# A change to a kernel

A Trainium2 kernel in Tile for eight cores. Each change is traced through the code before it is run; then its result is given, and at the end why.

## The reference

~~~python
import numpy as np
import jax
import jax.numpy as jnp
def _softmax(x, axis=-1):
    return jax.nn.softmax(x, axis=axis)
def _gelu(x):
    return jax.nn.gelu(x, approximate=True)
def _silu(x):
    return jax.nn.silu(x)
def _sigmoid(x):
    return jax.nn.sigmoid(x)
def _layernorm(x, axis=-1, eps=1e-5):
    m = jnp.mean(x, axis=axis, keepdims=True)
    v = jnp.var(x, axis=axis, keepdims=True)
    return (x - m) / jnp.sqrt(v + eps)
def _scatter_add(tgt, idx, src, axis=0):
    return tgt.at[idx].add(src)
def _segment_sum(src, seg, n):
    return jax.ops.segment_sum(src, seg, n)
kernel_name = 'mk_conv_seq_d2_conv_nchw256_8c8d96'
def setup_float32(seed: int = 0):
    np.random.seed(seed)
    _w = jnp.asarray
    def _rec_inputs():
        import jax
        import jax.numpy as jnp
        _gk = jax.random.key(0)
        x = -0.0002928 + 1 * jax.random.normal(jax.random.fold_in(_gk, 1), (4, 256, 64, 64), jnp.float32)
        return x
    x = _rec_inputs()
    def _L0_conv_setup():
        import jax, jax.numpy as jnp
        import numpy as np
        from jax import lax
        B, C, H, W = (4, 256, 64, 64)
        DN = ('NCHW', 'OIHW', 'NCHW')
        key = jax.random.key(0)
        k1, k2, k3, k4, k5 = jax.random.split(key, 5)
        x = jax.random.normal(k1, (B, C, H, W), dtype=jnp.float32)
        w1 = jax.random.normal(k2, (128, C, 7, 7), dtype=jnp.float32) * 0.02
        b1 = jax.random.normal(k3, (128,), dtype=jnp.float32) * 0.02
        w2 = jax.random.normal(k4, (49, 128, 1, 1), dtype=jnp.float32) * 0.02
        b2 = jax.random.normal(k5, (49,), dtype=jnp.float32) * 0.02
        return {'x': x, 'w1': w1, 'b1': b1, 'w2': w2, 'b2': b2}
    _L0_conv_all = _L0_conv_setup()
    _L0_conv_in = {k: v for k, v in _L0_conv_all.items() if k in ('w1', 'b1', 'w2', 'b2', )}
    del _L0_conv_all
    def _L1_conv_setup():
        import jax, jax.numpy as jnp
        import numpy as np
        EPS = 1e-05
        def _conv(x, w, stride=1, pad=0):
            return jax.lax.conv_general_dilated(x, w, window_strides=(stride, stride), padding=[(pad, pad), (pad, pad)], dimension_numbers=('NCHW', 'OIHW', 'NCHW'))
        def _bn_train(x, gamma, beta):
            mean = x.mean(axis=(0, 2, 3), keepdims=True)
            var = x.var(axis=(0, 2, 3), keepdims=True)
            xn = (x - mean) * jax.lax.rsqrt(var + EPS)
            return gamma[None, :, None, None] * xn + beta[None, :, None, None]
        key = jax.random.key(0)
        ks = jax.random.split(key, 4)
        N, Cin, H, W = (32, 256, 56, 56)
        mid = 64
        return {'x': jax.random.normal(ks[0], (N, Cin, H, W), jnp.float32), 'w1': jax.random.normal(ks[1], (mid, Cin, 1, 1), jnp.float32), 'g1': jnp.ones((mid,), jnp.float32), 'b1': jnp.zeros((mid,), jnp.float32), 'w2': jax.random.normal(ks[2], (mid, mid, 3, 3), jnp.float32), 'g2': jnp.ones((mid,), jnp.float32), 'b2': jnp.zeros((mid,), jnp.float32), 'w3': jax.random.normal(ks[3], (4 * mid, mid, 1, 1), jnp.float32), 'g3': jnp.ones((4 * mid,), jnp.float32), 'b3': jnp.zeros((4 * mid,), jnp.float32)}
    _L1_conv_all = _L1_conv_setup()
    _L1_conv_in = {k: v for k, v in _L1_conv_all.items() if k in ('w1', 'g1', 'b1', 'w2', 'g2', 'b2', 'w3', 'g3', 'b3', )}
    del _L1_conv_all
    return {
        "x": x,
        "L0_conv_w1": _L0_conv_in["w1"],
        "L0_conv_b1": _L0_conv_in["b1"],
        "L0_conv_w2": _L0_conv_in["w2"],
        "L0_conv_b2": _L0_conv_in["b2"],
        "L1_conv_w1": _L1_conv_in["w1"],
        "L1_conv_g1": _L1_conv_in["g1"],
        "L1_conv_b1": _L1_conv_in["b1"],
        "L1_conv_w2": _L1_conv_in["w2"],
        "L1_conv_g2": _L1_conv_in["g2"],
        "L1_conv_b2": _L1_conv_in["b2"],
        "L1_conv_w3": _L1_conv_in["w3"],
        "L1_conv_g3": _L1_conv_in["g3"],
        "L1_conv_b3": _L1_conv_in["b3"],
    }
def reference_float32(x, L0_conv_w1, L0_conv_b1, L0_conv_w2, L0_conv_b2, L1_conv_w1, L1_conv_g1, L1_conv_b1, L1_conv_w2, L1_conv_g2, L1_conv_b2, L1_conv_w3, L1_conv_g3, L1_conv_b3):
    import jax
    import jax.numpy as jnp
    def _L0_conv_ref(x, w1, b1, w2, b2):
        import jax, jax.numpy as jnp
        import numpy as np
        from jax import lax
        B, C, H, W = (4, 256, 64, 64)
        DN = ('NCHW', 'OIHW', 'NCHW')
        k = lax.conv_general_dilated(x, w1, window_strides=(1, 1), padding=[(6, 6), (6, 6)], rhs_dilation=(2, 2), dimension_numbers=DN) + b1[None, :, None, None]
        k = lax.conv_general_dilated(k, w2, window_strides=(1, 1), padding=[(0, 0), (0, 0)], dimension_numbers=DN) + b2[None, :, None, None]
        attn = jax.nn.softmax(k, axis=1)
        xp = jnp.pad(x, ((0, 0), (0, 0), (6, 6), (6, 6)))
        shifts = jnp.stack([xp[:, :, 2 * u:2 * u + x.shape[2], 2 * v:2 * v + x.shape[3]] for u in range(7) for v in range(7)], axis=1)
        return jnp.einsum('bkchw,bkhw->bchw', shifts, attn)
    def _L1_conv_ref(x, w1, g1, b1, w2, g2, b2, w3, g3, b3):
        import jax, jax.numpy as jnp
        import numpy as np
        EPS = 1e-05
        def _conv(x, w, stride=1, pad=0):
            return jax.lax.conv_general_dilated(x, w, window_strides=(stride, stride), padding=[(pad, pad), (pad, pad)], dimension_numbers=('NCHW', 'OIHW', 'NCHW'))
        def _bn_train(x, gamma, beta):
            mean = x.mean(axis=(0, 2, 3), keepdims=True)
            var = x.var(axis=(0, 2, 3), keepdims=True)
            xn = (x - mean) * jax.lax.rsqrt(var + EPS)
            return gamma[None, :, None, None] * xn + beta[None, :, None, None]
        residual = x
        h = jax.nn.relu(_bn_train(_conv(x, w1, 1, 0), g1, b1))
        h = jax.nn.relu(_bn_train(_conv(h, w2, 1, 1), g2, b2))
        h = _bn_train(_conv(h, w3, 1, 0), g3, b3)
        return jax.nn.relu(h + residual)
    def _gn(v, G=32, eps=1e-5):
        B_, C_, H_, W_ = v.shape
        g = v.reshape(B_, G, C_ // G, H_, W_)
        m = jnp.mean(g, axis=(2, 3, 4), keepdims=True)
        s = jnp.var(g, axis=(2, 3, 4), keepdims=True)
        return ((g - m) / jnp.sqrt(s + eps)).reshape(v.shape)
    def _ln_c(v, eps=1e-6):
        m = jnp.mean(v, axis=1, keepdims=True)
        s = jnp.var(v, axis=1, keepdims=True)
        return (v - m) / jnp.sqrt(s + eps)
    def _ln_t(v, eps=1e-5):
        m = jnp.mean(v, axis=-1, keepdims=True)
        s = jnp.var(v, axis=-1, keepdims=True)
        return (v - m) / jnp.sqrt(s + eps)
    def _to_tokens(v):
        B_, C_, H_, W_ = v.shape
        return v.reshape(B_, C_, H_ * W_).transpose(0, 2, 1)
    def _from_tokens(t, like):
        B_, C_, H_, W_ = like.shape
        return t.transpose(0, 2, 1).reshape(B_, C_, H_, W_)
    x = _L0_conv_ref(x, L0_conv_w1, L0_conv_b1, L0_conv_w2, L0_conv_b2)
    x = _L1_conv_ref(x, L1_conv_w1, L1_conv_g1, L1_conv_b1, L1_conv_w2, L1_conv_g2, L1_conv_b2, L1_conv_w3, L1_conv_g3, L1_conv_b3)
    return x
_drawn_inputs = setup_float32
def setup_float32(seed=0):
    import zlib
    import numpy as np
    out = dict(_drawn_inputs(seed))
    spreads = {'L1_conv_g1': (1.0, 0.2),
     'L1_conv_b1': (0.0, 0.1),
     'L1_conv_g2': (1.0, 0.2),
     'L1_conv_b2': (0.0, 0.1),
     'L1_conv_g3': (1.0, 0.2),
     'L1_conv_b3': (0.0, 0.1)}
    factors = {'L0_conv_b1': 8.0}
    for name, (base, spread) in spreads.items():
        noise = np.random.default_rng([zlib.crc32(name.encode()), seed]).standard_normal(out[name].shape)
        drawn = base * np.exp(spread * noise) if base else spread * noise
        out[name] = jnp.asarray(drawn.astype(out[name].dtype))
    for name, factor in factors.items():
        out[name] = (out[name] * factor).astype(out[name].dtype)
    return out
def setup_inputs():
    return {k: jnp.asarray(v).astype(jnp.bfloat16) for k, v in setup_float32(0).items()}
def reference(**inputs):
    out = reference_float32(**{k: v.astype(jnp.float32) for k, v in inputs.items()})
    return jax.tree.map(lambda v: v.astype(jnp.bfloat16), out)
~~~

## The kernel

This version passes the check below. Parts that the changes do not touch are left out, as marked.

~~~python
from contextlib import ExitStack
import ml_dtypes
import numpy as np
from concourse import bass, mybir
from concourse.kernels.custom_comms.operand import get_peer_info
from concourse.libnrt import ArmIdentity
BF = mybir.dt.bfloat16
F32 = mybir.dt.float32
ALU = mybir.AluOpType
ACT = mybir.ActivationFunctionType
ET = mybir.EngineType
AX = mybir.AxisListType
EPS = 1e-5
PAIRS = [((1, 1), (1, 2)), ((2, 1), (2, 2)), ((1, 3), (2, 3)), ((3, 1), (3, 2)), ((3, 3),)]
NT = {1: 4, 2: 4, 3: 3}
# ... lines 16 to 24 left out
def _consts():
    bf = ml_dtypes.bfloat16
    ident = np.eye(128, dtype=np.float32)
    zsel = np.zeros((128, 8, 15, 32), np.float32)
    for u in range(7):
        for v in range(7):
            for s in range(8):
                for wi in range(32):
                    if (wi - s + 3) % 8 == v:
                        zsel[u * 7 + v, s, u + 4, wi] = 1
    mask = np.zeros((128, 2, 16), np.float32)
    for q in range(128):
        for fw in range(2):
            for wl in range(16):
                mask[q, fw, wl] = abs(q % 32 - (2 * wl + fw)) <= 3
# ... lines 40 to 43 left out
        fold[64 + k, BOT, k] = 1
    cb = np.concatenate([ident, mask.reshape(128, 32), fold.reshape(128, 147)], 1).astype(bf)
    f2 = np.tile(np.eye(64, dtype=np.float32), (2, 2))
    selp = np.zeros((128, 3), np.float32)
    for r in range(8):
        selp[2 * r, 0], selp[2 * r, 1], selp[2 * r + 1, 2] = 1 / 16, -1 / 16, 1 / 16
    sel3 = np.zeros((128, 6), np.float32)
    for r in range(8):
        for m in range(2):
            sel3[4 * r + 2 * m, m] = 1 / 8
            sel3[4 * r + 2 * m, 2 + m] = -1 / 8
            sel3[4 * r + 2 * m + 1, 4 + m] = 1 / 8
    cf = np.concatenate([ident, f2, selp, sel3], 1).astype(np.float32)
# ... lines 57 to 63 stand in the diff
    es = ExitStack()
    cb_np, cf_np, z_np, hm_np = _consts()
    cb_d = nc.inline_tensor(cb_np, name="cbf")
    cf_d = nc.inline_tensor(cf_np, name="cf32")
    z_d = nc.inline_tensor(z_np, name="zsel")
    hm_d = nc.inline_tensor(hm_np, name="hmask")
    by_logical = {ArmIdentity(k, n=128).logical: ArmIdentity(k, n=128) for k in range(128)}
    pid = nc.partition_id()
    half = pid % 2
    pp = es.enter_context(tc.sbuf_pool(name="persist", bufs=1))
    R = [pp.tile([128, 8, 1024], BF, name=f"recv{k}") for k in range(4)]
    ev = [pp.tile([16 if i < 2 else 32, 128], F32, name=f"every{i}") for i in range(3)]
    halo = pp.tile([128, 64], F32, name="halo")
    cc = es.enter_context(
        tc.collective(
            replica_groups=[list(range(8))],
            shared_outs=[t[:] for t in (*R, *ev, halo)],
            sems=8,
        )
    )
# ... lines 84 to 90 stand in the diff
    fold = cb[:, 160:307].rearrange("p (a b) -> p a b", a=3)
    identf, foldf, selp, sel3 = cf[:, 0:128], cf[:, 128:256], cf[:, 256:259], cf[:, 259:265]
    xT = pp.tile([128, 4, 6, 256], BF, name="xT")
    w2T = pp.tile([128, 64], BF, name="w2T")
    w2Tp = pp.tile([128, 128], BF, name="w2Tp")
# ... lines 96 to 101 stand in the diff
    dp = es.enter_context(tc.sbuf_pool(name="dpool", bufs=1))
    ps = es.enter_context(tc.psum_pool(name="ps", bufs=1))
    psB = es.enter_context(tc.psum_pool(name="psB", bufs=3))
    def bank(name, dt=F32):
        return psB.tile([128, 512 if dt == F32 else 1024], dt, name=name, tag="b")
    acc = [ps.tile([128, 512], F32, name=f"acc{k}", tag=f"acc{k}") for k in range(5)]
    early_cm = tc.sbuf_pool(name="early", bufs=1)
    ep = early_cm.__enter__()
# ... lines 110 to 194 stand in the diff
        g32 = wp.tile([128, 3, 3, 64], BF, name="G32")
        g22 = wp.tile([128, 3, 3, 64], BF, name="G22")
        for mu in range(4):
            nc.vector.tensor_tensor(g12[:, mu], wv[:, 2 * mu, 0:6:2], wv[:, 2 * mu, 1:6:2], ALU.add)
        for mu in range(3):
            nc.vector.tensor_tensor(wu2[:, mu], wv[:, 2 * mu], wv[:, 2 * mu + 1], ALU.add)
        for mu in range(3):
            nc.vector.tensor_tensor(g22[:, mu], wu2[:, mu, 0:6:2], wu2[:, mu, 1:6:2], ALU.add)
        for mu in range(3):
            nc.vector.tensor_tensor(
                g32[:, mu], wv[:, 2 * mu + 1, 0:6:2], wv[:, 2 * mu + 1, 1:6:2], ALU.add
            )
        def g(a, b, mu, mv):
            if a == 2:
                if mu == 3:
                    return g(1, b, 3, mv)
                if b == 2:
                    return g22[:, mu, mv] if mv < 3 else wu2[:, mu, 6]
                return wu2[:, mu, 2 * mv + (b == 3)]
            u = 2 * mu + (a == 3)
            if b == 2:
                if mv == 3:
                    return wv[:, u, 6]
                return (g12 if a == 1 else g32)[:, mu, mv]
            return wv[:, u, 2 * mv + (b == 3)]
        W[m] = g
    D = {}
    def transform(m):
        xm = xr[:, m].rearrange("p (i f) w -> p i f w", f=4)
        nc.scalar.copy(ra[1][:, :, :, 6:70], xm[:, :, 2:4, :])
        nc.vector.tensor_tensor(ra[0][:, :, :, 6:70], xm[:, :, 0:2, :], xm[:, :, 2:4, :], ALU.subtract)
        nc.vector.tensor_tensor(
            ra[2][:, 0:10, :, 6:70], xm[:, 1:11, 0:2, :], xm[:, 0:10, 2:4, :], ALU.subtract
        )
        for prod in [p for pr in PAIRS for p in pr]:
            a, b = prod
            d = dp.tile([128, 11, 4, 19], BF, name=f"D{a}{b}")
            n = 11 if a < 3 else 10
            src = ra[a - 1][:, 0:n].rearrange("p i h w -> p (i h) w").rearrange("p g (j f) -> p g f j", f=4)
            dst = d[:, 0:n].rearrange("p i (h w) j -> p (i h) w j", h=2)
            def tap(off, src=src, cnt=19):
                return src[:, :, off % 4 : off % 4 + 2, off // 4 : off // 4 + cnt]
            if b == 2:
                nc.scalar.copy(dst, tap(2))
            elif b == 1:
                nc.vector.tensor_tensor(dst, tap(0), tap(2), ALU.subtract)
            else:
                nc.vector.tensor_tensor(dst[:, :, :, 0:18], tap(4, cnt=18), tap(2, cnt=18), ALU.subtract)
            D[a, b] = d
    def make_xT(m):
        xm = xr[:, m].rearrange("p (r h) (w f) -> p r h f w", h=2, f=2)
        xcv = xc[:].rearrange("p (h f) r w -> p h f r w", h=2)
        for h in range(2):
            nc.gpsimd.tensor_copy(
                xcv[:, h, :, 1:23, :].rearrange("p f r w -> p r f w"), xm[:, :, h, :, :]
            )
        for c in range(4):
            b = bank("pxT", BF)
            for k in range(6):
                nc.tensor.transpose(
                    b[:, k * 128 : k * 128 + 128],
                    xc[:, c, 4 * k : 4 * k + 4, :].rearrange("p r w -> p (r w)"),
                    ident,
                )
            dst = xT[:, c, :, m * 128 : m * 128 + 128]
            src = b[:, 0:768].rearrange("p (k c) -> p k c", k=6)
            if c % 2:
# ... lines 262 to 277 stand in the diff
            seq = []
            for i in range(max(len(s0), len(s1))):
                seq += s0[i : i + 1] + s1[i : i + 1]
        else:
            s = [(pr[0], mu, mv) for mu in range(3) for mv in range(3)]
            seq = [(i % 2, p, mu, mv) for i, (p, mu, mv) in enumerate(s)]
# ... lines 284 to 289 stand in the diff
                D[a, b][:, mu : mu + 8, :, mv : mv + 16],
                start=(m == 0 and h not in seen),
                stop=(m == 1 and i == last[h]),
            )
# ... lines 294 to 305 stand in the diff
        nc.tensor.transpose(pw1[:, m * 64 : m * 64 + 64], w1c[:, m * 128 : m * 128 + 128], ident[0:64, 0:64])
    nc.scalar.copy(w1cT[:].rearrange("p m o -> p (m o)"), pw1[:, 0:128])
    w2d = ep.tile([64, 9, 2, 64], BF, name="w2d")
    for h in range(2):
        nc.gpsimd.tensor_copy(w2d[:, :, h, :], w2c[:].rearrange("o i t -> o t i"))
    pw2 = bank("pw2c", BF)
    for t in range(9):
        nc.tensor.transpose(
            pw2[:, t * 64 : t * 64 + 64], w2d[:, t].rearrange("o h i -> o (h i)"), ident[0:64, 0:64]
        )
    tv = pw2[:, 0:576].rearrange("p (y x o) -> p y x o", y=3, x=3)
    nc.vector.tensor_copy(WB[0:64, 0, :, 0:64], tv[0:64, 1])
    nc.vector.tensor_copy(WB[0:64, 0, :, 64:128], tv[0:64, 0])
    nc.vector.tensor_copy(WB[0:64, 1, :, 64:128], tv[0:64, 2])
    nc.vector.tensor_copy(WB[64:128, 0, :, 0:64], tv[64:128, 0])
    nc.vector.tensor_copy(WB[64:128, 1, :, 0:64], tv[64:128, 2])
    nc.vector.tensor_copy(WB[64:128, 1, :, 64:128], tv[64:128, 1])
    w3d = ep.tile([128, 2, 2, 64], BF, name="w3d")
    for h in range(2):
        nc.gpsimd.tensor_copy(w3d[:, :, h, :], w3c[:])
    pw3 = bank("pw3c", BF)
    for m in range(2):
        nc.tensor.transpose(
# ... lines 329 to 340 stand in the diff
        if k == 1:
            nc.scalar.activation(p[:], acc[k][:], ACT.Identity, bias=bcol[:])
# ... lines 343 to 349 stand in the diff
            for i, (k, f) in enumerate(lst):
                nc.tensor.matmul(
                    L[:, t * 49 : t * 49 + 49],
                    P[k][:, t * 128 : t * 128 + 128],
                    fold[:, f],
                    start=(t == 0 and i == 0),
                    stop=(i == len(lst) - 1),
                    skip_group_check=True,
                )
        Lv = L[:, 0:196].rearrange("p (t k) -> p t k", t=4)
        mx = lp.tile([128, 4], F32, name="mx", bufs=2)
        nc.vector.reduce_max(mx[:], Lv, axis=AX.X)
        e = lp.tile([128, 4, 49], F32, name="e", bufs=2)
        nc.vector.tensor_tensor(e[:], Lv, mx[:].unsqueeze(2).to_broadcast([128, 4, 49]), ALU.subtract)
        nc.scalar.activation(e[:], e[:], ACT.Exp)
        sm = lp.tile([128, 4], F32, name="sm", bufs=2)
        nc.vector.tensor_reduce(sm[:], e[:], axis=AX.X, op=ALU.add)
# ... lines 367 to 372 stand in the diff
        aT = lp.tile([49, 8, 4, 16], BF, name="aT", bufs=2)
        nc.scalar.copy(aT[:].rearrange("p a b c -> p (a b c)"), pt[0:49, 0:512])
        for b in range(3):
            rhs_ok = [rh for rh in range(2) if (2 * rh + fh, b) not in ((0, 2), (3, 0))]
            G = bank("G")
            Gv = G[:].rearrange("p (r t c j s) -> p r t c j s", r=2, t=4, c=4, j=4)
            av = aT[:].rearrange("p (t r) c (j s) -> p r t c s j", r=2, s=4)
            for rh in rhs_ok:
                r = 2 * rh + fh
                for s4 in range(4):
                    s = 2 * s4 + fw
                    ri = 4 * (b - 1) - r + 7
                    nc.tensor.matmul(
                        Gv[:, rh, :, :, :, s4],
                        zs[0:49, s, ri : ri + 4, :].rearrange("p a b -> p (a b)"),
                        av[:, rh, :, :, s4, :],
                        start=True,
                        stop=True,
                        skip_group_check=True,
                    )
            r0, r1 = rhs_ok[0], rhs_ok[-1] + 1
            n = (r1 - r0) * 16
            nc.vector.tensor_tensor(
                A[fh][:, b, r0:r1].rearrange("p r t c (w f) -> p f (r t c) w", f=2)[:, fw],
                G[:, r0 * 256 : r1 * 256].rearrange("p (g w) -> p g w", w=16),
# ... lines 398 to 407 stand in the diff
                bv = b[:].rearrange("p (t r h w f) -> p t h f r w", t=2, r=2, h=2, f=2)
                first = True
                for t2 in range(2):
                    t = tp * 2 + t2
                    for c in range(4):
                        for db in (1, 0, 2):
                            rs = slice(0, 2)
                            if (fh, db) == (0, 2):
                                rs = slice(1, 2)
                            if (fh, db) == (1, 0):
                                rs = slice(0, 1)
                            nc.tensor.matmul(
                                bv[:, t2, c // 2, c % 2, rs, :],
                                xT[:, c, t + db, m * 128 : m * 128 + 128],
                                A[fh][:, db, rs, t, c, :],
                                start=first,
                                stop=(db == 2),
                                skip_group_check=True,
                            )
                            first = False
                dst = Y[:, m].rearrange("p (g f) w -> p g (f w)", f=4)[
                    :, 4 * tp : 4 * tp + 4, 128 * fh : 128 * fh + 128
                ]
                src = b[:].rearrange("p (g w) -> p g w", g=4)
                if tp == 0:
# ... lines 433 to 462 stand in the diff
        pr = bank(f"prow{i}")
        nc.tensor.matmul(pr[0:ncol, 0:128], st[:, 0:ncol], fold_m, start=True, stop=True)
        row = small(ncol, 128, f"row{i}")
        nc.vector.tensor_copy(row[:], pr[0:ncol, 0:128])
        inc = cc.remote_dma_broadcast_einops(
            ev[i][:], row[:], remote_sem=sem_st[i], repeat="R s f -> S (R s) f"
        )
        return inc
    def bn_local(i, tiles):
        bs = lp.tile([128, len(tiles), 6], F32, name=f"bs{i}")
        for j, t in enumerate(tiles):
            nc.vector.bn_stats(bs[:, j], t)
        st = small(128, 2, f"st{i}")
        nc.vector.bn_aggr(st[:], bs[:].rearrange("p a b -> p (a b)"))
        nc.vector.scalar_tensor_tensor(st[:, 1:2], st[:, 0:1], st[:, 0:1], st[:, 1:2], ALU.mult, ALU.add)
        return st
    def bn_affine(i):
        pg = bank(f"pg{i}")
        nc.tensor.matmul(pg[:, 0:3], ev[i][:], selp[0:16, :], start=True, stop=True)
        v = small(128, 1, f"v{i}")
        sc = small(128, 1, f"sc{i}")
        bi = small(128, 1, f"bi{i}")
        nc.vector.tensor_scalar(v[:], pg[:, 1:2], pg[:, 0:1], pg[:, 2:3], ALU.mult, ALU.add)
        nc.vector.tensor_scalar(v[:], v[:], 0.0, EPS, ALU.max, ALU.add)
        nc.vector.reciprocal(v[:], v[:])
        nc.scalar.sqrt(v[:], v[:])
        nc.vector.tensor_tensor(sc[:], v[:], gb[:, 2 * i : 2 * i + 1], ALU.mult)
# ... lines 490 to 498 stand in the diff
        info = get_peer_info(arm.pa, peer.pa)
        cc.remote_dma(
            halo[:],
            edge[:],
            remote_sem=sem_halo,
            pid=info.peer_pid,
            routing_id=info.peer_routing_id,
            dma_engine_mask=info.peer_dma_mask,
        )
    cc.wait_inc(sem_st[0], inc0, acquire=[ev[0][:]])
    cc.wait_inc(sem_halo, 16, acquire=[halo[:]])
    sc, bi = bn_affine(0)
# ... lines 511 to 534 stand in the diff
        n = 0
        for bl in range(2):
            for dx in range(3):
                nc.tensor.matmul(
                    c2[:],
                    WB[:, bl, dx, :],
                    S[:, 8 * jh + bl : 8 * jh + bl + 8, dx : dx + 64],
                    start=(n == 0),
                    stop=(n == 5),
                )
                n += 1
        C2.append(c2)
    st = bn_local(1, [c[:] for c in C2])
    inc1 = stats_exchange(1, st, 2, foldf)
# ... lines 549 to 583 stand in the diff
    nc.tensor.matmul(pg[:, 0:6], ev[2][:], sel3[0:32, :], start=True, stop=True)
    g3 = small(128, 6, "g3")
    nc.vector.tensor_copy(g3[:], pg[:, 0:6])
    v3 = small(128, 2, "v3")
    sc3 = small(128, 2, "sc3")
    bi3 = small(128, 2, "bi3")
    nc.vector.tensor_tensor(v3[:], g3[:, 0:2], g3[:, 2:4], ALU.mult)
    nc.vector.tensor_tensor(v3[:], v3[:], g3[:, 4:6], ALU.add)
    nc.vector.tensor_scalar(v3[:], v3[:], 0.0, EPS, ALU.max, ALU.add)
    nc.vector.reciprocal(v3[:], v3[:])
    nc.scalar.sqrt(v3[:], v3[:])
# ... lines 595 to 630 stand in the diff
                    for i in range(1, 8)
                )
                cc.wait_inc(sem_r[k], n, acquire=[R[k][:]])
# ... lines 634 to 647 stand in the diff
                    dma_engine_mask=info.peer_dma_mask,
                )
    es.close()
~~~

## The check

Each version is built for the chip and then run in the instruction-level simulator with its race detector on. The run must end, and the outputs must be finite and agree with the reference within bounds. A version can fail by a data race, a semaphore race, a deadlock, NaN or inf, wrong values, a read of memory that it has not written, or a refusal by the build. The simulator fills memory that was never written with NaN and refuses most reads of bytes that still belong to an earlier tile. Tile gives a tile its slot at its first write; tiles of one tag take their slots in the order in which the code first writes them, while other ready work may be reordered; a deadlock over slots is found when the kernel is built.

## Change 1, to the kernel above

~~~diff
--- before.py
+++ after.py
@@ -57,7 +57,7 @@
     hm = np.zeros((2, 128), np.float32)
     hm[0, :64] = 1
     hm[1, 64:] = 1
-    return cb, cf, zsel.reshape(128, -1).astype(bf), hm
+    return cb, cf, zsel[:49].reshape(49, -1).astype(bf), hm
 def kernel(tc, ins, outs):
     nc = tc.nc
     out = outs[0]
@@ -84,7 +84,7 @@
     sem_st, sem_halo, sem_r = cc.sems[0:3], cc.sems[3], cc.sems[4:8]
     cb = pp.tile([128, 128 + 32 + 147], BF, name="cb")
     cf = pp.tile([128, 256 + 9], F32, name="cf")
-    zs = pp.tile([128, 8, 15, 32], BF, name="zs")
+    zs = pp.tile([49, 8, 15, 32], BF, name="zs")
     hmask = pp.tile([128, 1], F32, name="hmask_t")
     ident = cb[:, 0:128]
     mask = cb[:, 128:160].rearrange("p (a b) -> p a b", a=2)
@@ -96,6 +96,7 @@
     bcol = pp.tile([128, 1], F32, name="bcol")
     w1cT = pp.tile([128, 2, 64], BF, name="w1cT")
     w3T = pp.tile([128, 256], BF, name="w3T")
+    w3z = pp.tile([128, 2, 256], BF, name="w3z")
     WB = pp.tile([128, 2, 3, 128], BF, name="WB")
     gb = pp.tile([128, 8], F32, name="gb")
     wp = es.enter_context(tc.sbuf_pool(name="wpool", bufs=2))
@@ -110,85 +111,91 @@
     xr = ep.tile([128, 2, 44, 64], BF, name="xr")
     ra = [ep.tile([128, 11, 2, 76], BF, name=f"ra{a}") for a in range(3)]
     xc = ep.tile([128, 4, 24, 32], BF, name="xc")
+    for h in range(2):
+        nc.vector.memset(xr[:, :, 38 * h : 38 * h + 6, :], 0.0)
     for t in ra:
-        nc.gpsimd.memset(t[:], 0.0)
-    nc.vector.memset(xr[:, 0], 0.0)
-    nc.vector.memset(xr[:, 1], 0.0)
-    nc.gpsimd.memset(xc[:], 0.0)
+        nc.gpsimd.memset(t[:, :, :, 0:6], 0.0)
+        nc.gpsimd.memset(t[:, :, :, 70:76], 0.0)
+    for r in (0, 23):
+        nc.gpsimd.memset(xc[:, :, r, :], 0.0)
     x = ins["x"]
     def load_x(m):
-        cs = slice(m * 128, m * 128 + 128)
-        nc.sync.dma_start(out=xr[:, m, 6:38, :], in_=x[0, cs, bass.ds(half * 32, 32), :])
         nc.sync.dma_start(
-            out=xr[:, m, bass.ds(38 - 38 * half, 6), :], in_=x[0, cs, bass.ds(32 - 6 * half, 6), :]
+            out=xr[:, m, bass.ds(6 - 6 * half, 38), :],
+            in_=x[0, m * 128 : m * 128 + 128, bass.ds(half * 26, 38), :],
         )
     w1d = ins["L0_conv_w1"]
-    def load_w1(m):
-        t = ep.tile([128, 128, 49], BF, name="w1raw", bufs=2)
+    w1t = [ep.tile([128, 128, 49], BF, name="w1raw", bufs=2) for _ in range(2)]
+    def load_w1(m, c0, c1):
         nc.sync.dma_start(
-            out=t[:].rearrange("o c t -> o (c t)"),
-            in_=w1d[:, m * 128 : m * 128 + 128].rearrange("o c u v -> o (c u v)"),
-        )
-        return t
+            out=w1t[m][:, c0:c1].rearrange("o c t -> o (c t)"),
+            in_=w1d[:, m * 128 + c0 : m * 128 + c1].rearrange("o c u v -> o (c u v)"),
+        )
     w2raw = ep.tile([49, 128], BF, name="w2raw")
     b1c = ep.tile([128, 1], BF, name="b1c")
     b2c = ep.tile([128, 1], BF, name="b2c")
-    nc.vector.memset(b2c[:], 0.0)
     nc.vector.memset(w2T[:], 0.0)
     nc.vector.memset(w2Tp[:], 0.0)
-    nc.vector.memset(WB[:], 0.0)
+    nc.vector.memset(b2c[:], 0.0)
+    load_w1(0, 0, 64)
     nc.scalar.dma_start(out=cb[:], in_=cb_d[:, :])
     nc.scalar.dma_start(out=w2raw[:], in_=ins["L0_conv_w2"].rearrange("k o a b -> k (o a b)"))
     load_x(0)
-    w1t = [load_w1(0)]
-    nc.scalar.dma_start(out=b1c[:], in_=ins["L0_conv_b1"].rearrange("(o a) -> o a", a=1))
-    nc.scalar.dma_start(out=b2c[64:113, :], in_=ins["L0_conv_b2"].rearrange("(o a) -> o a", a=1))
+    load_w1(0, 64, 128)
     load_x(1)
-    w1t.append(load_w1(1))
+    load_w1(1, 0, 128)
+    nc.sync.dma_start(out=b1c[:], in_=ins["L0_conv_b1"].rearrange("(o a) -> o a", a=1))
+    nc.sync.dma_start(out=b2c[64:113, :], in_=ins["L0_conv_b2"].rearrange("(o a) -> o a", a=1))
     nc.sync.dma_start(out=zs[:].rearrange("p a b c -> p (a b c)"), in_=z_d[:, :])
     nc.sync.dma_start(out=cf[:], in_=cf_d[:, :])
     nc.sync.dma_start(out=hmask[:], in_=hm_d[bass.ds(half, 1), :].rearrange("a p -> p a"))
+    w1c = ep.tile([64, 256], BF, name="w1c")
+    nc.sync.dma_start(out=w1c[:], in_=ins["L1_conv_w1"].rearrange("o c a b -> o (c a b)"))
+    w2c = ep.tile([64, 64, 9], BF, name="w2c")
+    nc.sync.dma_start(
+        out=w2c[:].rearrange("o i t -> o (i t)"), in_=ins["L1_conv_w2"].rearrange("o i a b -> o (i a b)")
+    )
+    w3c = ep.tile([128, 2, 64], BF, name="w3c")
+    nc.sync.dma_start(out=w3c[:], in_=ins["L1_conv_w3"].rearrange("(m o) c a b -> o m (c a b)", m=2))
     gbr = ep.tile([128, 8], BF, name="gbr")
     for i, nm in enumerate(("g1", "b1", "g2", "b2")):
         for h in range(2):
-            nc.gpsimd.dma_start(
+            nc.sync.dma_start(
                 out=gbr[h * 64 : h * 64 + 64, i : i + 1],
                 in_=ins["L1_conv_" + nm].rearrange("(o a) -> o a", a=1),
             )
     for i, nm in enumerate(("g3", "b3")):
-        nc.gpsimd.dma_start(
+        nc.sync.dma_start(
             out=gbr[:, 4 + 2 * i : 6 + 2 * i], in_=ins["L1_conv_" + nm].rearrange("(m o) -> o m", m=2)
         )
-    w1c = ep.tile([64, 256], BF, name="w1c")
-    nc.gpsimd.dma_start(out=w1c[:], in_=ins["L1_conv_w1"].rearrange("o c a b -> o (c a b)"))
-    w2c = ep.tile([64, 64, 9], BF, name="w2c")
-    nc.gpsimd.dma_start(
-        out=w2c[:].rearrange("o i t -> o (i t)"), in_=ins["L1_conv_w2"].rearrange("o i a b -> o (i a b)")
-    )
-    w3c = ep.tile([128, 2, 64], BF, name="w3c")
-    nc.gpsimd.dma_start(out=w3c[:], in_=ins["L1_conv_w3"].rearrange("(m o) c a b -> o m (c a b)", m=2))
+    nc.gpsimd.memset(WB[:], 0.0)
+    nc.gpsimd.memset(w3z[:], 0.0)
+    es.enter_context(tc.manual_schedule(engines={ET.PE}))
     pw = bank("pw2", BF)
     nc.tensor.transpose(pw[:, 0:49], w2raw[:, :], ident[0:49, 0:49])
     nc.vector.tensor_copy(w2T[:, 0:49], pw[:, 0:49])
     nc.vector.tensor_copy(w2Tp[:, 64:113], pw[:, 0:49])
-    pb = bank("pbias")
-    nc.tensor.matmul(pb[:, 0:1], w2Tp[:], b1c[:], start=True, stop=True)
-    nc.vector.tensor_tensor(bcol[:], pb[:, 0:1], b2c[:], ALU.add)
+    def make_bias():
+        pb = bank("pbias")
+        nc.tensor.matmul(pb[:, 0:1], w2Tp[:], b1c[:], start=True, stop=True)
+        nc.vector.tensor_tensor(bcol[:], pb[:, 0:1], b2c[:], ALU.add)
     W = {}
     def fuse(m):
         w = wp.tile([128, 49, 64], BF, name="W")
+        nc.gpsimd.memset(w[:, :, 49:64], 0.0)
         for t0 in range(0, 49, 8):
             n = min(8, 49 - t0)
             b = bank("pfuse")
             for t in range(n):
                 nc.tensor.matmul(
-                    b[:, t * 64 : t * 64 + 64], w1t[m][:, :, t0 + t], w2T[:], start=True, stop=True
+                    b[:, t * 64 : t * 64 + 49], w1t[m][:, :, t0 + t], w2T[:, 0:49], start=True, stop=True
                 )
-            dst = w[:, t0 : t0 + n, :].rearrange("p a b -> p (a b)")
+            dst = w[:, t0 : t0 + n, 0:49]
+            src = b[:, 0 : n * 64].rearrange("p (t k) -> p t k", k=64)[:, :, 0:49]
             if (t0 // 8) % 2:
-                nc.vector.tensor_copy(dst, b[:, 0 : n * 64])
+                nc.vector.tensor_copy(dst, src)
             else:
-                nc.scalar.copy(dst, b[:, 0 : n * 64])
+                nc.scalar.copy(dst, src)
         wv = w[:].rearrange("p (u v) k -> p u v k", u=7)
         wu2 = wp.tile([128, 3, 7, 64], BF, name="WU2")
         g12 = wp.tile([128, 4, 3, 64], BF, name="G12")
@@ -262,16 +269,9 @@
                 nc.vector.tensor_copy(dst, src)
             else:
                 nc.scalar.copy(dst, src)
-    def conv(m, k):
+    def conv(m, k, lo=0, hi=None):
         pr = PAIRS[k]
         if len(pr) == 2:
-            seq = [
-                (h, pr[h], mu, mv)
-                for mu in range(NT[pr[0][0]])
-                for mv in range(NT[pr[0][1]])
-                for h in range(2)
-                if mu < NT[pr[h][0]] and mv < NT[pr[h][1]]
-            ]
             a0, a1 = pr
             s0 = [(0, a0, mu, mv) for mu in range(NT[a0[0]]) for mv in range(NT[a0[1]])]
             s1 = [(1, a1, mu, mv) for mu in range(NT[a1[0]]) for mv in range(NT[a1[1]])]
@@ -284,6 +284,9 @@
         last = {h: max(i for i, q in enumerate(seq) if q[0] == h) for h in range(2)}
         seen = set()
         for i, (h, (a, b), mu, mv) in enumerate(seq):
+            if not lo <= i < (len(seq) if hi is None else hi):
+                seen.add(h)
+                continue
             nc.tensor.matmul(
                 acc[k][h * 64 : h * 64 + 64, :],
                 W[m](a, b, mu, mv),
@@ -294,12 +297,16 @@
             seen.add(h)
     transform(0)
     fuse(0)
-    for k in range(5):
-        conv(0, k)
+    conv(0, 0)
+    conv(0, 1)
     make_xT(0)
     transform(1)
+    conv(0, 2)
     fuse(1)
+    make_bias()
+    conv(0, 3)
     make_xT(1)
+    conv(0, 4)
     nc.vector.tensor_copy(gb[:], gbr[:])
     pw1 = bank("pw1c", BF)
     for m in range(2):
@@ -329,12 +336,15 @@
             pw3[:, m * 128 : m * 128 + 128], w3d[:, m].rearrange("o h c -> o (h c)"), ident
         )
     nc.scalar.copy(w3T[:], pw3[:, 0:256])
+    for h in range(2):
+        nc.gpsimd.tensor_copy(w3z[64 * h : 64 * h + 64, h, :], w3T[64 * h : 64 * h + 64, :])
     early_cm.__exit__(None, None, None)
     lp = es.enter_context(tc.sbuf_pool(name="late", bufs=1, reuse_waits="tile"))
     A = [lp.tile([128, 3, 2, 4, 4, 32], BF, name=f"A{f}") for f in range(2)]
     Y = lp.tile([128, 2, 32, 64], BF, name="Y")
     S = lp.tile([128, 17, 66], BF, name="S")
-    nc.gpsimd.memset(S[:], 0.0)
+    nc.gpsimd.memset(S[:, :, 0:1], 0.0)
+    nc.gpsimd.memset(S[:, :, 65:66], 0.0)
     P = {}
     def evacP(k):
         p = lp.tile([128, 512], BF, name=f"P{k}")
@@ -343,7 +353,8 @@
         else:
             nc.scalar.copy(p[:], acc[k][:])
         P[k] = p
-    def phase(fh, fw):
+    AT = {}
+    def phaseL(fh, fw):
         L = bank("L")
         lst = PHASE[fh, fw]
         for t in range(4):
@@ -367,6 +378,9 @@
         nc.vector.reciprocal(sm[:], sm[:])
         at = lp.tile([128, 4, 49], BF, name="at", bufs=2)
         nc.vector.tensor_tensor(at[:], e[:], sm[:].unsqueeze(2).to_broadcast([128, 4, 49]), ALU.mult)
+        AT[fh, fw] = at
+    def phaseG(fh, fw):
+        at = AT[fh, fw]
         pt = bank("pat", BF)
         for t in range(4):
             nc.tensor.transpose(pt[0:49, t * 128 : t * 128 + 128], at[:, t, :], ident)
@@ -398,10 +412,19 @@
                 mask[:, fw].unsqueeze(1).to_broadcast([128, n, 16]),
                 ALU.mult,
             )
-    H1 = {}
+    HX = ps.tile([128, 512], F32, name="HX", tag="acc0")
+    HZ = ps.tile([128, 512], F32, name="HZ", tag="acc1")
+    def conv1(dst, hp, row, i0, n, p0, first):
+        for m in range(2):
+            nc.tensor.matmul(
+                dst[hp * 64 : hp * 64 + 64, p0 * 64 : (p0 + n) * 64],
+                w1cT[:, m, :],
+                Y[:, m].rearrange("p (i f) w -> p i f w", f=4)[:, i0 : i0 + n, row, :],
+                start=(m == 0 and first),
+                stop=(m == 1),
+                skip_group_check=True,
+            )
     def involute(fh):
-        h1 = ps.tile([128, 512], F32, name=f"H1_{fh}", tag=f"acc{fh}")
-        H1[fh] = h1
         for m in range(2):
             for tp in range(2):
                 b = bank("py")
@@ -433,30 +456,33 @@
                     nc.vector.tensor_copy(dst, src)
                 else:
                     nc.scalar.copy(dst, src)
-        for hp in range(2):
-            for m in range(2):
-                nc.tensor.matmul(
-                    h1[hp * 64 : hp * 64 + 64, :],
-                    w1cT[:, m, :],
-                    Y[:, m].rearrange("p (i f) w -> p i f w", f=4)[:, :, 2 * fh + hp, :],
-                    start=(m == 0),
-                    stop=(m == 1),
-                )
-    for k in range(2):
-        conv(1, k)
-        evacP(k)
-    phase(0, 0)
-    conv(1, 2)
+    conv(1, 0)
+    evacP(0)
+    conv(1, 1)
+    evacP(1)
+    conv(1, 2, 0, 12)
+    phaseL(0, 0)
+    conv(1, 2, 12)
     evacP(2)
-    phase(0, 1)
-    conv(1, 3)
+    conv(1, 3, 0, 14)
+    phaseL(0, 1)
+    phaseG(0, 0)
+    conv(1, 3, 14)
     evacP(3)
-    phase(1, 0)
-    involute(0)
     conv(1, 4)
     evacP(4)
-    phase(1, 1)
+    phaseL(1, 0)
+    phaseG(0, 1)
+    phaseL(1, 1)
+    involute(0)
+    phaseG(1, 0)
+    conv1(HX, 1, 1, 0, 8, 0, True)
+    conv1(HZ, 0, 0, 0, 8, 0, True)
+    phaseG(1, 1)
     involute(1)
+    conv1(HZ, 1, 3, 0, 7, 1, True)
+    conv1(HZ, 1, 3, 7, 1, 0, False)
+    conv1(HX, 0, 2, 0, 8, 0, True)
     def small(n, cols, name):
         return lp.tile([n, cols], F32, name=name)
     def stats_exchange(i, st, ncol, fold_m):
@@ -490,9 +516,8 @@
         nc.vector.tensor_scalar(bi[:], pg[:, 1:2], sc[:], gb[:, 2 * i + 1 : 2 * i + 2], ALU.mult, ALU.add)
         return sc, bi
     edge = small(128, 64, "edge")
-    nc.scalar.copy(edge[0:64, :], H1[0][0:64, 0:64])
-    nc.scalar.copy(edge[64:128, :], H1[1][64:128, 448:512])
-    st = bn_local(0, [H1[0][:], H1[1][:]])
+    nc.scalar.copy(edge[:], HZ[:, 0:64])
+    st = bn_local(0, [HZ[:], HX[:]])
     inc0 = stats_exchange(0, st, 2, foldf)
     for arm in tc.SwitchCoreId([ET.Pool], n=128):
         peer = by_logical[arm.logical ^ 1]
@@ -511,24 +536,17 @@
     scm = small(128, 2, "scm")
     nc.vector.tensor_tensor(scm[:, 0:1], sc[:], hmask[:], ALU.mult)
     nc.vector.tensor_tensor(scm[:, 1:2], bi[:], hmask[:], ALU.mult)
-    for fh in range(2):
-        hv = H1[fh][:].rearrange("p (i w) -> p i w", i=8)
-        nc.scalar.activation(
-            S[0:64, fh : fh + 15 : 2, 1:65], hv[0:64], ACT.Relu, bias=bi[0:64], scale=sc[0:64]
-        )
-        nc.scalar.activation(
-            S[64:128, fh + 1 : fh + 16 : 2, 1:65],
-            hv[64:128],
-            ACT.Relu,
-            bias=bi[64:128],
-            scale=sc[64:128],
-        )
-    nc.scalar.activation(
-        S[0:64, 16, 1:65], halo[0:64], ACT.Relu, bias=scm[0:64, 1:2], scale=scm[0:64, 0:1]
-    )
-    nc.scalar.activation(
-        S[64:128, 0, 1:65], halo[64:128], ACT.Relu, bias=scm[64:128, 1:2], scale=scm[64:128, 0:1]
-    )
+    xv = HX[:].rearrange("p (i w) -> p i w", i=8)
+    zv = HZ[:].rearrange("p (i w) -> p i w", i=8)
+    nc.vector.tensor_scalar(S[:, 2:15:2, 1:65], zv[:, 1:8], sc[:], bi[:], ALU.mult, ALU.add)
+    nc.vector.tensor_scalar(S[:, 2:15:2, 1:65], S[:, 2:15:2, 1:65], 0.0, None, ALU.max)
+    nc.scalar.activation(S[:, 1:16:2, 1:65], xv, ACT.Relu, bias=bi[:], scale=sc[:])
+    nc.scalar.activation(S[0:64, 0, 1:65], zv[0:64, 0], ACT.Relu, bias=bi[0:64], scale=sc[0:64])
+    nc.scalar.activation(S[64:128, 16, 1:65], zv[64:128, 0], ACT.Relu, bias=bi[64:128], scale=sc[64:128])
+    for hs, slot in ((slice(0, 64), 16), (slice(64, 128), 0)):
+        hv = S[hs, slot, 1:65]
+        nc.gpsimd.tensor_scalar(hv, halo[hs], scm[hs, 0:1], scm[hs, 1:2], ALU.mult, ALU.add)
+        nc.gpsimd.tensor_scalar(hv, hv, 0.0, None, ALU.max)
     C2 = []
     for jh in range(2):
         c2 = ps.tile([128, 512], F32, name=f"C2_{jh}", tag=f"acc{2 + jh}")
@@ -549,35 +567,51 @@
     cc.wait_inc(sem_st[1], inc1, acquire=[ev[1][:]])
     sc, bi = bn_affine(1)
     H2 = []
+    hs = small(128, 2, "hs")
     for jh in range(2):
         h2 = lp.tile([128, 512], BF, name=f"H2_{jh}")
-        nc.scalar.activation(h2[:], C2[jh][:], ACT.Relu, bias=bi[:], scale=sc[:])
+        nc.scalar.activation(h2[:], C2[jh][:], ACT.Relu, bias=bi[:], scale=sc[:], accum_out=hs[:, jh : jh + 1])
         H2.append(h2)
-    slots = [("acc0", ps), ("acc1", ps), ("acc4", ps), ("acc2", ps), ("acc3", ps)]
+    slots = ["acc0", "acc1", "acc4", "acc2", "acc3"]
     cnt = [0]
-    def conv3(m, jh, par):
-        tag = slots[cnt[0] % 5][0]
+    def conv3(m, q):
+        tag = slots[cnt[0] % 5]
         cnt[0] += 1
         t = ps.tile([128, 512], F32, name="c3", tag=tag)
-        nc.tensor.matmul(
-            t[:],
-            w3T[par * 64 : par * 64 + 64, m * 128 : m * 128 + 128],
-            H2[jh][par * 64 : par * 64 + 64, :],
-            start=True,
-            stop=True,
-        )
+        for par in range(2):
+            nc.tensor.matmul(
+                t[:].rearrange("p (j r w) -> p r j w", r=2, w=64)[:, par],
+                w3z[:, par, m * 128 : m * 128 + 128],
+                H2[q // 2][:, 256 * (q % 2) : 256 * (q % 2) + 256],
+                start=(par == 0),
+                stop=True,
+                skip_group_check=True,
+            )
         return t
-    bs3 = lp.tile([128, 2, 4, 6], F32, name="bs3")
-    for jh in range(2):
-        for m in range(2):
-            for par in range(2):
-                t = conv3(m, jh, par)
-                nc.vector.bn_stats(bs3[:, m, 2 * jh + par], t[:])
+    bs3 = lp.tile([128, 4, 6], F32, name="bs3")
+    sq3 = small(128, 4, "sq3")
+    for q in range(4):
+        t = conv3(0, q)
+        nc.vector.bn_stats(bs3[:, q], t[:])
+        t = conv3(1, q)
+        junk = lp.tile([128, 512], BF, name="junk", bufs=2)
+        nc.scalar.activation(junk[:], t[:], ACT.Square, accum_out=sq3[:, q : q + 1])
+    hst = small(128, 1, "hst")
+    hsb = lp.tile([128, 2], BF, name="hsb")
+    nc.vector.tensor_tensor(hst[:], hs[:, 0:1], hs[:, 1:2], ALU.add)
+    nc.vector.tensor_copy(hsb[:, 0:1], hst[:])
+    nc.vector.tensor_tensor(hsb[:, 1:2], hst[:], hsb[:, 0:1], ALU.subtract)
+    pm = bank("pm")
+    for i in range(2):
+        nc.tensor.matmul(pm[:, 0:1], w3T[:, 128:256], hsb[:, i : i + 1], start=(i == 0), stop=(i == 1))
     st3 = small(128, 4, "st3")
-    for m in range(2):
-        s = st3[:, 2 * m : 2 * m + 2]
-        nc.vector.bn_aggr(s, bs3[:, m].rearrange("p a b -> p (a b)"))
-        nc.vector.scalar_tensor_tensor(s[:, 1:2], s[:, 0:1], s[:, 0:1], s[:, 1:2], ALU.mult, ALU.add)
+    nc.vector.tensor_scalar(st3[:, 2:3], pm[:, 0:1], 1 / 2048, None, ALU.mult)
+    nc.vector.tensor_reduce(st3[:, 3:4], sq3[:], axis=AX.X, op=ALU.add)
+    nc.vector.tensor_scalar(st3[:, 3:4], st3[:, 3:4], 1 / 2048, None, ALU.mult)
+    nc.vector.bn_aggr(st3[:, 0:2], bs3[:].rearrange("p a b -> p (a b)"))
+    nc.vector.scalar_tensor_tensor(
+        st3[:, 1:2], st3[:, 0:1], st3[:, 0:1], st3[:, 1:2], ALU.mult, ALU.add
+    )
     inc2 = stats_exchange(2, st3, 4, identf)
     cc.wait_inc(sem_st[2], inc2, acquire=[ev[2][:]])
     pg = bank("pg3")
@@ -595,36 +629,30 @@
     nc.vector.tensor_tensor(sc3[:], v3[:], gb[:, 4:6], ALU.mult)
     nc.vector.tensor_tensor(bi3[:], g3[:, 2:4], sc3[:], ALU.mult)
     nc.vector.tensor_tensor(bi3[:], bi3[:], gb[:, 6:8], ALU.add)
-    F = [lp.tile([128, 16, 64], BF, name=f"F{k}") for k in range(4)]
-    for k in range(4):
-        jh, m = k // 2, k % 2
-        for par in range(2):
-            t = conv3(m, jh, par)
+    F = [lp.tile([128, 2, 512], BF, name=f"F{k}") for k in range(4)]
+    for q in range(4):
+        for m in range(2):
+            t = conv3(m, q)
             tmp = lp.tile([128, 512], F32, name="ftmp", bufs=3)
             nc.vector.scalar_tensor_tensor(
-                tmp[:].rearrange("p (j w) -> p j w", j=8),
-                t[:].rearrange("p (j w) -> p j w", j=8),
+                tmp[:],
+                t[:],
                 sc3[:, m : m + 1],
-                Y[:, m, 16 * jh + par : 16 * jh + 16 : 2, :],
+                Y[:, m, 8 * q : 8 * q + 8, :].rearrange("p h w -> p (h w)"),
                 ALU.mult,
                 ALU.add,
             )
-            nc.scalar.activation(
-                F[k][:, par:16:2, :],
-                tmp[:].rearrange("p (j w) -> p j w", j=8),
-                ACT.Relu,
-                bias=bi3[:, m : m + 1],
-            )
-    def dst(r, k):
-        jh, m = k // 2, k % 2
-        h = 32 * (r % 2) + 16 * jh
-        return out[r // 2, m * 128 : m * 128 + 128, h : h + 16, :].rearrange("c h w -> c (h w)")
+            nc.scalar.activation(F[q][:, m], tmp[:], ACT.Relu, bias=bi3[:, m : m + 1])
+    def dst(r, q):
+        h = 32 * (r % 2) + 8 * q
+        return out[r // 2, :, h : h + 8, :].rearrange("(m c) h w -> c m (h w)", m=2)
     for arm in tc.SwitchCoreId([ET.Pool, ET.SP, ET.Activation], n=128):
         r = arm.logical % 8
         if r == 0:
             q = 0
             for k in range(4):
-                nc.sync.dma_start(out=dst(0, k), in_=F[k][:].rearrange("p h w -> p (h w)"))
+                for m in range(2):
+                    (nc.sync if m else nc.scalar).dma_start(out=dst(0, k)[:, m], in_=F[k][:, m])
             for k in range(4):
                 n = sum(
                     bin(get_peer_info(by_logical[arm.logical + i].pa, arm.pa).peer_dma_mask).count("1")
@@ -634,14 +662,14 @@
                 for i in range(1, 8):
                     q += 1
                     eng = nc.sync if q % 2 else nc.scalar
-                    eng.dma_start(out=dst(i, k), in_=R[k][:, i, :])
+                    eng.dma_start(out=dst(i, k), in_=R[k][:, i, :].rearrange("p (m f) -> p m f", m=2))
         else:
             peer = by_logical[arm.logical - r]
             info = get_peer_info(arm.pa, peer.pa)
             for k in range(4):
                 cc.remote_dma(
                     R[k][:, r, :],
-                    F[k][:].rearrange("p h w -> p (h w)"),
+                    F[k][:].rearrange("p m f -> p (m f)"),
                     remote_sem=sem_r[k],
                     pid=info.peer_pid,
                     routing_id=info.peer_routing_id,
~~~

### Trace

1. The hunks, in order.
 - `_consts`, `zs`: zsel is cut to 49 partitions.
 - `w3z` [128,2,256] is added.
 - Setup: memsets of `xr`, `ra` and `xc` are narrowed, `load_x` becomes one DMA, `load_w1` takes column ranges, small loads move to SP, and the `WB` memset moves to GpSimd.
 - `tc.manual_schedule(engines={ET.PE})` is entered; bias becomes `make_bias`; `fuse` writes 49 of each 64 columns.
 - `conv` gains `lo`/`hi`; the m=0 sequence is interleaved with `make_xT`, `transform(1)` and `fuse(1)`.
 - `w3z` is filled; the `S` memset is narrowed; `phase` is split into `phaseL`/`phaseG`.
 - `H1` becomes `HX`/`HZ` (tags acc0, acc1) through `conv1`; the `S` fills are rewritten.
 - conv3 works by quarter `q` with two matmuls; BN3 statistics come partly from `accum_out`; `F`, `dst` and the remote layout follow.

2. `zs`. Its use is `zs[0:49, s, ri : ri + 4, :]`, within 49 partitions, and the source has 49 rows. Closes.

3. `xr`. Row r holds x row 32·half − 6 + r. For half 0, `bass.ds(6 - 6 * half, 38)` is rows 6..43 from x 0..37; for half 1 it is rows 0..37 from x 26..63. Both agree. The zero rows 0..5 and 38..43 are memset first, and Tile orders the overlapping write. Rows 6..37 are always loaded. Closes.

4. `ra`, `xc`: is anything unwritten read? `ra[0]` and `ra[1]` get columns 6:70 in all 11 rows, and `ra[2]` in `0:10`; the read is `[:, 0:n]` with n = 10 for a = 3. Columns 0:6 and 70:76 are memset. `xc` rows 1:23 are copied for both h and both f, and rows 0 and 23 are zeroed. Closes.

5. `fuse`. For n = 8 the outputs are columns t·64..t·64+48, and `src` takes only `0:49` of each 64. Every matmul has `start=True`, which by the Trainium skill's page on PSUM clears bits and not data, so earlier columns survive. `w[:, :, 49:64]` is zeroed by GpSimd. Closes.

6. The m=0 order. The code now runs `transform(0)`, `fuse(0)`, `conv(0, 0)`, `conv(0, 1)`, `make_xT(0)`, `transform(1)`, `conv(0, 2)`, `fuse(1)`, `make_bias()`, `conv(0, 3)`, `make_xT(1)`, `conv(0, 4)`. Which tiles does `conv(0, 2)` read? Its moving operand is `D[a, b][:, mu : mu + 8, :, mv : mv + 16]`. `D` is one Python dictionary with keys (a, b) and no m. `transform(m)` makes a new tile `d` for each product and ends with `D[a, b] = d`. The loop `for prod in [p for pr in PAIRS for p in pr]` covers all nine products, so once `transform(1)` has been traced every entry names the tile of `xr[:, 1]`.

7. By hand. `conv(0, 0)` and `conv(0, 1)` are traced before `transform(1)`; they take D11, D12, D21, D22 of channels 0..127 with `W[0]`, correctly. `conv(0, 2)`, first trip: i = 0, h = 0, (a, b) = (1, 3); the stationary operand is `W[0](1, 3, 0, 0)` and the moving operand is `D[1, 3]`, now the tile from channels 128..255. A middle trip, i = 12 of 24, is h = 0, (1, 3), tap 6, with the same tile. The last, i = 23, is (2, 3), mu = 3, mv = 2, again channels 128..255. `conv(0, 3)` and `conv(0, 4)` do the same with (3,1), (3,2) and (3,3).

8. Could scheduling or slots restore the old data? The tile is chosen in Python at tracing; reordering cannot change which tile an instruction names. With `dp` at `bufs=1`, the second D13 takes the slot once the first D13's accessors are done, and the first has no matmul reader left. The read is therefore tracked, of written finite data, not stale or unwritten bytes. Does the changed `conv` carry a saved D? The hunk adds only `lo`, `hi` and the skip; the D line is unchanged. The suspicion stands: acc2, acc3 and acc4 receive W[0]·x[128:256] + W[1]·x[128:256], and x[0:128] is absent.

9. Does this block? D11 of m=1 waits for `conv(0, 0)`, which precedes on PE. D13 of m=1 needs only its own `ra` tiles, which wait for D tiles of m=0 written by Vector and Scalar. `conv(0, 2)` then waits for that write. No cycle.

10. The split `conv`. Pair 2 has 24 entries, cut as 0..11 and 12..23. In m = 1 no `start` is set, and `stop` comes at the last index. Nothing else touches acc2 in between. Closes.

11. `phaseL`/`phaseG`, `at` with bufs=2. Writes: (0,0), (0,1), (1,0), (1,1). The third needs G(0,0) done, and the fourth G(0,1) done; both stand earlier in the code. `involute(0)` follows G(0,0) and G(0,1), and `involute(1)` follows G(1,1). No deadlock is visible.

12. `HX`/`HZ`. Tag acc0 is free after `evacP(0)`. HZ's upper half: `conv1(HZ, 1, 3, 0, 7, 1, True)` clears the bank's bits for partitions 64..127; the call with `first=False` then overwrites columns 0..63 in m = 0 and adds in m = 1, as the Trainium skill states for clear bits. Row map: S lower slot s holds row 2s, upper 2s − 1. HX position i, rows 4i+2 and 4i+1, goes to s = 2i+1. HZ position p, rows 4p and 4p−1, goes to s = 2p. Position 0 gives rows 0 and 31 to slots 0 and 16. The halo fills lower 16 and upper 0. Only columns 0 and 65 of `S` need zeros. GpSimd reads `halo` and `scm`, both SBUF. Closes.

13. conv3. par = 0 with start clears the bank and writes its 4×64 columns; par = 1 without start finds clear bits in the other columns and overwrites. H2[q // 2] columns 256·(q % 2) give rows j; `(j r w)` restores natural order, matching `Y[:, m, 8 * q : 8 * q + 8, :]`. `w3z` zeroes the other parity. Closes.

14. BN3. `hs` sums the 512 values per partition for each jh; `w3T` has both halves equal, so the matmul sums both parities over 2048 pixels, and 1/2048 fits. `sq3` covers four quarters of 512, also 2048. `F` is (m f), matching `dst` with `c m (h w)`, so remote layouts agree. Closes.

15. Size of the fault in step 8. `evacP(2..4)` feed the logits; `phaseL(0,0)` runs before `evacP(2)` and so uses only P0 and P1, and that phase is clean. The later phases depend on the spoiled accumulators. Half the channels are replaced there by unrelated random data, so logit errors are about as large as the logits, roughly 0.5. Softmax weights move by tens of percent, the L0 output with them, and BN1 rescales that small output to unit variance, so the error is not damped.

16. Weighing. The `D` overwrite is certain on every schedule and gives finite numbers. The unfamiliar `manual_schedule` call is the only other risk, and no printed line speaks against it. The forecast is a run that ends with finite but wrong outputs.

Verdict before the run: it gives wrong values (chance of passing: 4 in 100).

### Result

The version gave wrong values.

~~~text
AssertionError: relative error 5.057265e-01 > 2e-2
assert 0.5057265176280386 < 0.02
~~~

## Trying a fix

Steps 6 to 8 and 15 found it: the relative error 0.5057 against 2e-2 is the loss of `x[0:128]` from acc2, acc3 and acc4. The repair must trace `transform(1)` after the last m=0 reader of `D`; keying `D` by m would instead add slot waits across `fuse(1)`.

~~~diff
--- before.py
+++ after.py
@@ -301,5 +301,4 @@
     conv(0, 1)
     make_xT(0)
-    transform(1)
     conv(0, 2)
     fuse(1)
@@ -308,4 +307,5 @@
     make_xT(1)
     conv(0, 4)
+    transform(1)
     nc.vector.tensor_copy(gb[:], gbr[:])
     pw1 = bank("pw1c", BF)
~~~

Every `conv(0, k)` now takes the tiles of channels 0..127, and every `conv(1, k)` those of 128..255. The PE order is unchanged, no tile is added, and each D slot passes on only after readers already traced. A second fault in the bank flags of `HZ` or in the BN3 sums could have been hidden by the large error, but steps 12 to 14 hold by hand. Chance of passing: 90 in 100.

The patched version passed the check.

The run confirms that the outputs match the reference again once `transform(1)` follows `conv(0, 4)`; the patched version was not run on a chip. This cures the fault and gives up the early place of `transform(1)` in the interleave. "must trace" is too strict: keying `D` by (m, a, b) at store and lookup would also give each call its own tile, though that version was not run. Its slot waits are no reason to prefer the patch: with `bufs=1`, D31 of m=1 waits for `conv(0, 3)` in both.

## Why change 1 failed

The deciding rule comes from the code: a Python lookup fixes the operand when the instruction is traced. In the earlier passing kernel all five `conv(0, k)` calls stood before `transform(1)`; that order protected the lookup. A chip would compute the same wrong sums, since the wrong operand is in the program.

The trace in hindsight. Steps 6 to 8 decided it, and they hold: the dictionary without m, the trips of `conv(0, 2)`, and the unchanged D line. Recounted, pair 2 has 24 matmuls, 12 for each half, and i = 12 is tap 6 of (1, 3), as stated.

Step 16 left `manual_schedule` open; the first run got as far as the output comparison, which settles that it builds and ends, and the patched version passes with it. Step 15's tens of percent for the softmax weights was an estimate; the run shows only the final relative error. The orderings in steps 12 to 14 stay in the patched version, which supports them in the simulator. The trace named no second fault, and the passing run shows none.

To carry over. When calls are reordered to interleave two passes of a loop, check every Python dictionary or list that both passes fill under the same key: each lookup takes whatever tile was stored last before that call is traced.
